# A change to a kernel

A Trainium2 kernel in Tile for eight cores. Each change is traced through the code before it is run; then its result is given, and at the end why.

## The inputs

From the reference program:

~~~python
kernel_name = 'mk_perceiver_d1_seqx_r4_191c13'
~~~

The reference program's inputs, by name, type and shape, before any split over the cores:

~~~text
x: bfloat16 [128, 32, 1024]
ctx_1024: bfloat16 [128, 257, 256]
mask_SxS2_ff0: bfloat16 [32, 257]
L0_attn_Lambda_ri: bfloat16 [64, 2]
L0_attn_p_ri: bfloat16 [64, 2]
L0_attn_q_ri: bfloat16 [64, 2]
L0_attn_Vc_ri: bfloat16 [64, 64, 2]
L0_attn_Ct_ri: bfloat16 [1, 64, 2]
L0_attn_Bp: bfloat16 [64, 1]
L0_attn_D: bfloat16 [1]
L0_attn_log_step: bfloat16 [1]
L0_ffn_A_w: bfloat16 [512, 1024]
L0_ffn_B_w: bfloat16 [1024, 512]
L0_ffn_Wq_w: bfloat16 [16, 1024]
L0_ffn_keys: bfloat16 [64, 16]
~~~

## The kernel

This version passes the check below. Parts that the changes do not touch are left out, as marked.

~~~python
import numpy as np
import ml_dtypes
import concourse.bass as bass
import concourse.tile as tile
from concourse import mybir
from concourse.kernels.custom_comms.operand import DstId, get_peer_info, remote_transfer
from concourse.libnrt import PhysicalAddress
A = mybir.AluOpType
F = mybir.ActivationFunctionType
AX = mybir.AxisListType
f32 = mybir.dt.float32
bf16 = mybir.dt.bfloat16
PSUM = bass.MemoryType.PSUM
NB = 16
NT = 4
EPS = 1e-5
def input_shard_spec():
    c = ("core_a", "core_b", "hbm")
    return {"x": (c, None, None), "ctx_1024": (c, None, None),
            "L0_ffn_A_w": (c, None), "L0_ffn_B_w": (c, None)}
def _consts():
    p = np.arange(128)
    ident = np.eye(128)
    onehot = (np.arange(256)[None, :] % 32 == p[:, None] % 32).astype(float)
    col = np.arange(32)
    indk = np.zeros((128, 4, 2, 32))
    for bi in range(4):
        for h in range(2):
            indk[:, bi, h, :] = col[None, :] == (bi * 8 + h * 4 + p[:, None] // 32)
    cb = np.concatenate([ident, onehot, indk.reshape(128, 256), np.kron(np.eye(4), np.eye(32)[::-1])], axis=1)
    k = np.arange(1024)
    phi = np.pi * k / 1024
# ... lines 33 to 49 left out
def kernel(tc, ins, outs):
    nc = tc.nc
    V, S, T, G = nc.vector, nc.scalar, nc.tensor, nc.gpsimd
# ... lines 53 to 59 left out
    with ExitStack() as es:
        sb1 = es.enter_context(tc.tile_pool(name="sb1", bufs=1))
        sb2 = es.enter_context(tc.tile_pool(name="sb2", bufs=2))
        sb3 = es.enter_context(tc.tile_pool(name="sb3", bufs=3))
        pmm = es.enter_context(tc.tile_pool(name="pmm", bufs=1, space=PSUM))
        pff = es.enter_context(tc.tile_pool(name="pff", bufs=1, space=PSUM))
        p1 = es.enter_context(tc.tile_pool(name="p1", bufs=1, space=PSUM))
        dr = es.enter_context(tc.tile_pool(name="dr", bufs=1, space=bass.MemoryType.DRAM))
        banks = es.enter_context(ExitStack())
        psc = banks.enter_context(tc.tile_pool(name="psc", bufs=2, space=PSUM))
        pq4 = None
        every = sb1.tile([128, 7, NT, 1024], bf16, name="every")
        wall = sb1.tile([128, 8, 1024], bf16, name="wall")
        xf = x[:, :, :].flatten_outer_dims()
        xt = [sb1.tile([128, 1024], bf16, name=f"x{t}") for t in range(NT)]
        cn = []
        def load_ctx(t, parts, extra=None):
            c = sb1.tile([128, 4, 2, 256], bf16, name=f"ctx{t}", tag="cx", bufs=3)
            cn.append(c)
            n = 4 // parts
            for i in range(parts):
                nc.sync.dma_start(
                    out=c[:, i * n:(i + 1) * n].rearrange("p b c f -> p b (c f)"),
                    in_=ctx[t * 4 + i * n:t * 4 + (i + 1) * n, 0:256, :].rearrange("b (p c) f -> p b (c f)", c=2))
                if extra is not None and i == 0:
                    nc.sync.dma_start(out=extra[:], in_=mask[:, :].unsqueeze(0).broadcast_to([4, 32, 257]))
        prm_b = sb1.tile([64, 6], bf16, name="prm_b")
        lam_b = sb1.tile([64, 2], bf16, name="lam_b")
        vc_b = sb1.tile([64, 64, 2], bf16, name="vc_b")
        bp_b = sb1.tile([64, 64], bf16, name="bp_b")
        ls_b = sb1.tile([64, 1], bf16, name="ls_b")
        d_b = sb1.tile([1, 1], bf16, name="d_b")
        cb = sb1.tile([128, 768], bf16, name="cb")
        cf = sb1.tile([128, 640], f32, name="cf")
        ck = sb1.tile([128, 129], f32, name="ck")
        ar = sb1.tile([128, 2], f32, name="ar")
        arall = sb1.tile([128, 8, 2], f32, name="arall")
        warm = sb1.tile([1, 1], f32, name="warm")
        V.memset(warm[:], 0.0)
        v256 = sb1.tile([32, NT, 33], bf16, name="v256")
        V.memset(v256[:], 1.0)
        ctl = sb1.tile([NB, 256], bf16, name="ctl")
        nc.scalar.dma_start(out=xt[0][:, 512:1024], in_=xf[0:128, 512:1024])
        S.activation(warm[:], warm[:], F.Exp)
        nhalf = sb1.tile([128, 1], f32, name="nhalf")
        V.memset(nhalf[:], -0.5)
        mrep = sb1.tile([128, 257], bf16, name="mrep")
# ... lines 107 to 119 left out
        def load_v256(eng, t):
            eng.dma_start(
                out=v256[:, t, 0:32],
                in_=ctx[t * 4:t * 4 + 4, 256, :].rearrange("b (g d) -> b g d", d=32))
        load_v256(nc.gpsimd, 0)
        ident = cb[:, 0:128]
        onehot = cb[:, 128:384]
        flip = cb[:, 640:768]
        indk = cb[:, 384:640].rearrange("p (b h c) -> p b h c", b=4, h=2)
        a_s = sb1.tile([80, 1024], bf16, name="a_s")
        b_s = sb1.tile([128, 512], bf16, name="b_s")
        ky = sb1.tile([64, 80], bf16, name="ky")
# ... lines 132 to 138 left out
        nc.sync.dma_start(out=a_s[64:80], in_=ins["L0_ffn_Wq_w"][:, :])
        nc.sync.dma_start(out=ky[:, 64:80], in_=ins["L0_ffn_keys"][:, :])
        nc.sync.dma_start(out=b_s[:], in_=ins["L0_ffn_B_w"][:, :])
        for t in range(2, NT):
            nc.sync.dma_start(out=xt[t][:], in_=xf[t * 128:(t + 1) * 128, :])
            load_ctx(t, 1)
        v33 = [sb1.tile([128, 4, 2, 8, 33], bf16, name=f"v33_{t}") for t in range(2)]
        for t in range(2):
            V.memset(v33[t][:, :, :, :, 32:33], 1.0)
        V.memset(ky[:, 0:64], 0.0)
        mz = sb1.tile([128, 32], bf16, name="mz")
        V.memset(mz[:], 0.0)
        mrows = [sb1.tile([128, 128], bf16, name=f"mrow{i}") for i in range(2)]
        for m in mrows:
            V.memset(m[:], 0.0)
        crow = sb1.tile([128, 1024], bf16, name="crow")
        V.memset(crow[:], 0.0)
        k256 = sb1.tile([128, 2, NB], bf16, name="k256")
        def tail_keys():
            V.tensor_copy(mz[0:32, :], mrep[0:32, 256:257].broadcast_to([32, 32]))
            ptl = p1.tile([128, 2, NB], bf16, name="ptl", tag="tr")
            for h in range(2):
                T.transpose(ptl[:, h], ctl[:, h * 128:(h + 1) * 128], ident[0:NB, 0:NB])
            V.tensor_copy(k256[:], ptl[:])
        kd = sb1.tile([128, NT, 4, 2, 32], bf16, name="kd")
        vd = sb1.tile([32, 2, 4, 8, 33], bf16, name="vd")
        def tails_k(t):
            for h in range(2):
                (V if t == 0 else G).tensor_tensor(
                    kd[:, t, :, h, :], indk[:, :, h, :],
                    k256[:, h, t * 4:t * 4 + 4].unsqueeze(2).broadcast_to([128, 4, 32]), A.mult)
        def tails_v(t):
            G.tensor_tensor(
                vd[:, t % 2].rearrange("p b g e -> p (b g) e"),
                ident[0:32, 0:32].unsqueeze(2).broadcast_to([32, 32, 33]),
                v256[:, t, :].unsqueeze(1).broadcast_to([32, 32, 33]), A.mult)
        def rstd_of(mv, name, scale=1.0):
            ve = sb3.tile([128, 2], f32, name=name, tag="rstd")
            if scale == 1.0:
                V.tensor_scalar(ve[:, 0:1], mv[:, 1:2], EPS, None, A.add)
            else:
                V.tensor_scalar(ve[:, 0:1], mv[:, 1:2], EPS, scale, A.add, A.mult)
            G.tensor_tensor(ve[:, 1:2], ve[:, 0:1], nhalf[:], A.pow)
            return ve[:, 1:2]
        def stats(src, name):
            st = sb3.tile([128, 2, 6], f32, name=name + "s", tag="bst")
            for i in range(2):
                V.bn_stats(st[:, i], src[:, i * 512:(i + 1) * 512])
            mv = sb3.tile([128, 2], f32, name=name + "m", tag="bmv")
            V.bn_aggr(mv[:], st[:])
            return mv
        rcs = sb1.tile([128, 16, 8], f32, name="rcs")
        xp, qT, et, kT, ex, an, x1T = {}, {}, {}, {}, {}, {}, {}
        qs = {}
        def q_stats(t):
            if t == 0:
                mv = stats(xt[t], f"q{t}")
                rs = rstd_of(mv, f"qr{t}", 32.0)
            xp[t] = sb2.tile([128, 2, 4, 4, 32], bf16, name="xp", bufs=3)
            for h in range(2):
                (V if t == 0 else G).tensor_copy(xp[t][:, h], xt[t][:, h * 512:(h + 1) * 512].rearrange("p (g r d) -> p r g d", g=4, r=4))
            if t:
                mv = stats(xt[t], f"q{t}")
                rs = rstd_of(mv, f"qr{t}", 32.0)
            qs[t] = (mv, rs)
        def q_norm(t):
            mv, rs = qs[t]
            qn = sb2.tile([128, 1024], bf16, name="qn", bufs=1)
            V.tensor_scalar(qn[:], xp[t][:].rearrange("p h r g d -> p (h r g d)"), mv[:, 0:1], rs, A.subtract, A.mult)
            qs[t] = qn
        def q_trans(t):
            pq = p1.tile([128, 2, 4, 128], bf16, name="pq", tag="tr")
            qv = qs[t][:].rearrange("p (h r k) -> p h r k", h=2, r=4)
            for h in range(2):
                for r in range(4):
                    T.transpose(pq[:, h, r], qv[:, h, r], ident)
            qT[t] = sb2.tile([128, 2, 4, 128], bf16, name="qT")
            V.tensor_copy(qT[t][:], pq[:])
        def q_tail(t, safe=False):
            pe = p1.tile([32, 128], f32, name="pe", tag="tr")
# ... lines 219 to 227 left out
            et[t] = sb2.tile([32, 128], bf16, name="et")
            S.activation(et[t][:], pe[:], F.Exp)
        def keys(i):
            t, bi = divmod(i, 4)
            pk = p1.tile([128, 2, 256], bf16, name="pk", tag="tr")
            for h in range(2):
                for c in range(2):
                    T.transpose(pk[:, h, c * 128:(c + 1) * 128], cn[t][:, bi, c, h * 128:(h + 1) * 128], ident)
            kT[i] = sb2.tile([128, 2, 256], bf16, name="kT", bufs=3)
            V.tensor_copy(kT[i][:], pk[:])
        def vals(i):
            t, bi = divmod(i, 4)
            G.tensor_copy(v33[t % 2][:, bi, :, :, 0:32], cn[t][:, bi].rearrange("p c (g d) -> p c g d", d=32))
        pss = {}
        def scores(i, safe=False):
            t, bi = divmod(i, 4)
            ps = [psc.tile([128, 2, 2, 2, 128], f32, name="ps") for _ in range(2)]
# ... lines 245 to 265 left out
        def expo(i, gp):
            e = sb3.tile([128, 2, 2, 2, 128], bf16, name="e", bufs=4)
            S.activation(e[:], pss[i][gp][:], F.Exp)
            ex[i, gp] = e
        nmT = {}
        place = select = None
        def max_setup():
            nonlocal place, select
            place = sb1.tile([8, 56], bf16, name="place")
            V.memset(place[:], 0.0)
            V.tensor_copy(place[:, 24:32], ident[0:8, 0:8])
            select = sb1.tile([128, 8, 128], bf16, name="select", tag="s4a")
            V.tensor_copy(select[:], ident[:, 0:8].unsqueeze(2).broadcast_to([128, 8, 128]))
        def maxes(i):
            t, bi = divmod(i, 4)
            qb = sb1.tile([128, 2, 4, 32], bf16, name="qb", tag="s4b")
            V.tensor_copy(qb[:], qT[t][:, :, :, bi * 32:bi * 32 + 32])
            m8 = sb1.tile([128, 8], f32, name="m8", tag="s4c")
            for h in range(2):
                for g in range(4):
                    lo = 32 * g
                    pm = p1.tile([128, 257], f32, name="pmax", tag="pv")
# ... lines 288 to 293 left out
                    T.matmul(pm[:, 0:256], lhsT=lq, rhs=kT[i][lo:lo + 32, h, :], start=False, stop=False,
                             skip_group_check=True)
                    T.matmul(pm[:, 256:257], lhsT=lq, rhs=k256[lo:lo + 32, h, i:i + 1], start=False, stop=True,
                             skip_group_check=True)
                    V.tensor_reduce(m8[:, 4 * h + g:4 * h + g + 1], pm[:], AX.X, A.max)
            mb = sb1.tile([128, 8], bf16, name="m8b", tag="s4d")
            V.tensor_scalar(mb[:], m8[:], -1.0, None, A.mult)
            pt = p1.tile([8, 128], bf16, name="pmt", tag="tr")
            T.transpose(pt[:], mb[:], ident)
            nmT[i] = sb1.tile([128, 128], bf16, name=f"nmT{bi}", tag=f"nmT{bi}")
            V.memset(nmT[i][:], 0.0)
            V.tensor_copy(nmT[i][0:8, :], pt[:])
        pvs = {}
        def values(i, gp):
            t, bi = divmod(i, 4)
            if gp == 0:
                pv = pvs[i] = p1.tile([128, 8, 33], f32, name="pv", tag="pv")
                T.matmul(pv[:], lhsT=et[t][:], rhs=vd[:, t % 2, bi], start=True, stop=False, skip_group_check=True)
            pv = pvs[i]
            for g2 in range(2):
                for h in range(2):
                    g = h * 4 + gp * 2 + g2
                    for c in range(2):
                        T.matmul(pv[:, g, :], lhsT=ex[i, gp][:, g2, h, c, :], rhs=v33[t % 2][:, bi, c, g, :],
                                 start=False, stop=(gp == 1 and g2 == 1 and h == 1 and c == 1),
                                 skip_group_check=True)
            if gp == 0:
                return
            rc = rcs[:, i]
            V.reciprocal(rc, pv[:, :, 32])
            an[i] = sb1.tile([128, 8, 32], bf16, name=f"an{bi}", tag=f"an{bi}", bufs=2)
            V.tensor_tensor(an[i][:], pv[:, :, 0:32], rc.unsqueeze(2).broadcast_to([128, 8, 32]), A.mult)
        toep = sb1.tile([128, 1024], bf16, name="toep")
        def s4_gen():
            cosn, sinn, cosc = ck[:, 0:64], ck[:, 64:128], ck[:, 128:129]
            ec = cf[:, 0:256].rearrange("p (o i) -> p o i", o=16)
            dc, ds, tri = cf[:, 256:384], cf[:, 384:512], cf[:, 512:640]
            eye2 = sb1.tile([64, 128], f32, name="eye2", tag="s4d")
            G.tensor_copy(eye2[:].rearrange("p (c j) -> p c j", c=2),
                          ident[0:64, 0:64].unsqueeze(1).broadcast_to([64, 2, 64]))
            w = sb1.tile([64, 128], f32, name="s4w")
            G.tensor_tensor(w[:].rearrange("p (c j) -> p c j", c=2),
                            vc_b[:].rearrange("p j c -> p c j"),
                            bp_b[:].unsqueeze(1).broadcast_to([64, 2, 64]), A.mult)
            X = sb1.tile([64, 2, 2], f32, name="s4X")
            Y = sb1.tile([64, 2, 2], f32, name="s4Y")
            V.tensor_reduce(Y[:, 0, :], w[:].rearrange("p (c j) -> p c j", c=2), AX.X, A.add)
            G.tensor_copy(X[:], prm_b[:, 0:4].rearrange("p (a c) -> p a c", a=2))
            G.tensor_copy(Y[:, 1, :], prm_b[:, 4:6])
            prm = sb1.tile([64, 20], f32, name="prm")
            t1 = sb1.tile([64, 2, 2, 2], f32, name="s4t1")
            t2 = sb1.tile([64, 2, 2, 2], f32, name="s4t2")
            for i, tt in ((0, t1), (1, t2)):
                G.tensor_tensor(tt[:].rearrange("p a b c -> p a (b c)"),
                                X[:, :, i:i + 1].broadcast_to([64, 2, 4]),
                                Y[:].rearrange("p b c -> p (b c)").unsqueeze(1).broadcast_to([64, 2, 4]), A.mult)
            vm = prm[:, 0:16].rearrange("p (m a b c) -> p m a b c", m=2, a=2, b=2)
            G.tensor_tensor(vm[:, 0, :, :, 0], t1[:, :, :, 0], t2[:, :, :, 1], A.add)
            G.tensor_tensor(vm[:, 0, :, :, 1], t1[:, :, :, 1], t2[:, :, :, 0], A.subtract)
            G.tensor_copy(vm[:, 1, :, :, 0], vm[:, 0, :, :, 1])
            G.tensor_scalar(vm[:, 1, :, :, 1], vm[:, 0, :, :, 0], -1.0, None, A.mult)
            G.tensor_scalar(prm[:, 16:17], lam_b[:, 0:1], -1.0, None, A.mult)
            G.tensor_copy(prm[:, 17:18], lam_b[:, 1:2])
            ex = sb1.tile([64, 1], f32, name="s4ex")
            S.activation(ex[:], ls_b[:], F.Exp, scale=-1.0)
            G.tensor_scalar(prm[:, 18:19], ex[:], 2.0, None, A.mult)
            yield
            kpad = dr.tile([1, 1536], bf16, name="kpad")
            nc.sync.dma_start(out=kpad[:, 0:512], in_=crow[1:2, 0:512])
            pp = pmm.tile([128, 19], f32, name="pp", tag="mm")
            T.matmul(pp[:], lhsT=eye2[:], rhs=prm[:, 0:19], start=True, stop=True)
            pm = sb1.tile([128, 19], f32, name="pm")
            V.tensor_copy(pm[:], pp[:])
            a = sb1.tile([128, 64], f32, name="s4a")
            b = sb1.tile([128, 64], f32, name="s4b")
            c = sb1.tile([128, 64], f32, name="s4c")
            d = sb1.tile([128, 64], f32, name="s4d")
            V.tensor_scalar(a[:], cosn, pm[:, 16:17], None, A.mult)
            V.tensor_scalar(c[:], cosn, pm[:, 17:18], None, A.mult)
            V.scalar_tensor_tensor(b[:], sinn, pm[:, 18:19], c[:], A.mult, A.subtract)
            V.tensor_tensor(d[:], a[:], a[:], A.mult)
            V.tensor_tensor(c[:], b[:], b[:], A.mult)
            V.tensor_tensor(d[:], d[:], c[:], A.add)
            V.reciprocal(c[:], d[:])
            V.tensor_tensor(a[:], a[:], c[:], A.mult)
            V.tensor_tensor(b[:], b[:], c[:], A.mult)
            yield
            pt = pmm.tile([128, 8], f32, name="pt", tag="mm")
            for ab, part in ((a, slice(0, 8)), (b, slice(8, 16))):
                for h in range(2):
                    lo = 64 * h
                    T.matmul(pt[lo:lo + 64, :], lhsT=ab[lo:lo + 64, :], rhs=pm[lo:lo + 64, part],
                             start=(ab is a), stop=(ab is b), skip_group_check=True)
            ts = sb1.tile([128, 8], f32, name="s4ts")
            V.tensor_copy(ts[:], pt[:])
            z = sb1.tile([128, 14], f32, name="s4z")
            D, N, M, Q, W = (z[:, 2 * j:2 * j + 2] for j in range(5))
            G.tensor_scalar(D, ts[:, 6:8], cosc, None, A.mult)
            G.tensor_scalar(Q, ts[:, 2:4], ts[:, 4:5], None, A.mult)
            G.tensor_scalar(D[:, 0:1], D[:, 0:1], 1.0, None, A.add)
            G.tensor_scalar(W, ts[:, 2:4], ts[:, 5:6], None, A.mult)
            G.tensor_tensor(M, D, D, A.mult)
            G.tensor_tensor(N[:, 0:1], W[:, 1:2], Q[:, 0:1], A.subtract)
            G.tensor_tensor(z[:, 10:11], M[:, 0:1], M[:, 1:2], A.add)
            G.tensor_tensor(N[:, 1:2], W[:, 0:1], Q[:, 1:2], A.add)
            V.reciprocal(z[:, 11:12], z[:, 10:11])
            G.tensor_scalar(Q, N, D[:, 0:1], None, A.mult)
            G.tensor_scalar(W, N, D[:, 1:2], None, A.mult)
            G.tensor_tensor(z[:, 12:13], z[:, 11:12], cosc, A.mult)
            G.tensor_tensor(M[:, 0:1], W[:, 1:2], Q[:, 0:1], A.subtract)
            G.tensor_tensor(M[:, 1:2], W[:, 0:1], Q[:, 1:2], A.add)
            G.tensor_scalar(M, M, z[:, 12:13], None, A.mult)
            G.tensor_tensor(ar[:], M, ts[:, 0:2], A.subtract)
            inc = cc.remote_dma_broadcast_einops(arall[:], ar[:], remote_sem=cc.sems[3 * NT + 6],
                                                 repeat="R p f -> S p R f")
            cc.wait_inc(cc.sems[3 * NT + 6], inc, acquire=[arall[:]])
            yield
            pb = sb1.tile([128, 16, 16], f32, name="s4pb")
            V.tensor_tensor(pb[:], ec, arall[:].rearrange("p a b -> p (a b)").unsqueeze(1).broadcast_to([128, 16, 16]),
                            A.mult)
            bs = sb1.tile([128, 16], f32, name="s4bs")
            V.tensor_reduce(bs[:], pb[:], AX.X, A.add)
            yield
            pkk = p1.tile([128, 8], f32, name="pkk", tag="tr")
            T.matmul(pkk[:], lhsT=dc, rhs=bs[:, 0:8], start=True, stop=False)
            T.matmul(pkk[:], lhsT=ds, rhs=bs[:, 8:16], start=False, stop=True)
            ks = sb1.tile([128, 8], f32, name="ks")
            V.tensor_copy(ks[:], pkk[:])
            V.tensor_tensor(ks[0:1, 0:1], ks[0:1, 0:1], d_b[:], A.add)
            kb = sb1.tile([128, 8], bf16, name="kb")
            V.tensor_copy(kb[:], ks[:])
            nc.sync.dma_start(out=kpad[0, 512:1536].rearrange("(p e) -> p e", e=8), in_=kb[:])
            base = kpad[:]
            hank = sb1.tile([128, 1024], bf16, name="hank", tag="s4d")
            for g in range(4):
                src = bass.AP(base.tensor, base.offset + 512 - 31 - 128 * g, [[1, 32], [1, 1024]])
                nc.sync.dma_start(out=hank[32 * g:32 * g + 32, :], in_=src)
            cs = sb1.tile([128, 4, 8], f32, name="cs")
            G.tensor_copy(cs[:, 0], kb[:])
            for j, st in enumerate((1, 2, 4)):
                G.tensor_copy(cs[:, j + 1, 0:st], cs[:, j, 0:st])
                G.tensor_tensor(cs[:, j + 1, st:8], cs[:, j, st:8], cs[:, j, 0:8 - st], A.add)
            yield
            pc = p1.tile([128, 1], f32, name="pc", tag="pv")
            T.matmul(pc[:], lhsT=tri, rhs=cs[:, 3, 7:8], start=True, stop=True)
            cr = sb1.tile([128, 1], f32, name="cr")
            S.copy(cr[:], pc[:])
            crb = sb1.tile([128, 8], bf16, name="crb")
            G.tensor_scalar(crb[:], cs[:, 3], cr[:], None, A.add)
            nc.sync.dma_start(out=crow[0:1, :].rearrange("a (p e) -> a p e", e=8), in_=crb[:])
            for h in range(2):
                ph = (p1 if h else pmm).tile([128, 512], f32, name="ph", tag="tr" if h else "mm")
                T.matmul(ph[:], lhsT=flip, rhs=hank[:, h * 512:(h + 1) * 512], start=True, stop=True)
                (V.tensor_copy if h else S.copy)(toep[:, h * 512:(h + 1) * 512], ph[:])
        def conv(po, lhs, h, last=True, part=None):
            n = 0 if part != 1 else 1
            for hh in range(h + 1) if part is None else (part,):
                for r in range(4):
                    off = 512 * (h - hh) - 32 * r
                    if off >= 0:
                        o, w = po[:, :], toep[:, off:off + 512]
                    else:
                        o, w = po[:, -off:512], toep[:, 0:512 + off]
                    T.matmul(o, lhsT=lhs(hh, r), rhs=w, start=(n == 0), stop=(last and hh == h and r == 3),
                             skip_group_check=True)
                    n += 1
        mine = sb1.tile([128, 1024], bf16, name="mine")
        wT = sb1.tile([128, 8, 64], bf16, name="wT")
        def a_rhs(m):
            return wall[:, :, m * 64:(m + 1) * 64]
        def b_rhs(n, h):
            return wall[:, 4 * h:4 * h + 4, 512 + n * 128:512 + (n + 1) * 128]
        def weights_gen():
            am = sb1.tile([80, 1], f32, name="am")
            V.tensor_scalar(mine[0:80], a_s[:], -1.0 / 1024, None, A.mult, A.add, accum_out=am[:])
            V.tensor_scalar(a_s[:], a_s[:], am[:], None, A.add)
            yield
            pw = pff.tile([128, 8, 64], bf16, name="pwa", tag="ff")
            for m in range(8):
                T.transpose(pw[:, m], a_s[0:64, m * 128:(m + 1) * 128], ident[0:64, 0:64])
            V.tensor_copy(mine[:, 0:512], pw[:].rearrange("p j n -> p (j n)"))
            yield
            pw = pff.tile([128, 4, 128], bf16, name="pwb", tag="ff")
            for n in range(4):
                T.transpose(pw[:, n], b_s[:, n * 128:(n + 1) * 128], ident)
            V.tensor_scalar(mine[:, 512:1024], pw[:].rearrange("p j n -> p (j n)"), 2.0, None, A.mult)
            yield
            inc = cc.remote_dma_broadcast_einops(wall[:], mine[:], remote_sem=cc.sems[3 * NT + 5],
                                                 repeat="R p f -> S p R f")
            cc.wait_inc(cc.sems[3 * NT + 5], inc, acquire=[wall[:]])
            pk = p1.tile([80, 64], bf16, name="pkey", tag="tr")
            T.transpose(pk[:], ky[:], ident[0:64, 0:64])
            kyT = sb1.tile([80, 64], bf16, name="kyT")
            V.tensor_copy(kyT[64:80], pk[64:80])
            yield
            pw = pff.tile([128, 8, 64], f32, name="pwt", tag="ff")
            for m in range(8):
                T.matmul(pw[:, m], lhsT=a_s[64:80, m * 128:(m + 1) * 128], rhs=kyT[64:80, :], start=(m == 0),
                         stop=(m == 7), skip_group_check=True)
            V.tensor_copy(wT[:], pw[:])
        x2s, st2s = {}, {}
        def rest1(t):
            x1 = sb2.tile([128, 2, 4, 128], bf16, name="x1T")
            xv = xp[t][:].rearrange("p h r g d -> p h r (g d)")
            for h in range(2):
                px = pmm.tile([128, 4, 128], f32, name="px", tag="mm")
                for r in range(4):
                    T.matmul(px[:, r, :], lhsT=xv[:, h, r], rhs=ident, start=(r == 0), stop=False,
                             skip_group_check=True)
                for bi in range(4):
                    T.matmul(px[:, :, bi * 32:bi * 32 + 32],
                             lhsT=an[4 * t + bi][:, h * 4:h * 4 + 4, :],
                             rhs=ident.rearrange("p (r s) -> p r s", r=4), start=False, stop=(bi == 3),
                             skip_group_check=True)
                S.copy(x1[:, h], px[:])
                yield
            x1s = sb2.tile([128, 1024], bf16, name="x1s", bufs=2)
            st = sb3.tile([128, 2, 6], f32, name="c_st", tag="bst")
            for h in range(2):
                pi = pmm.tile([128, 512], f32, name="pi", tag="mm")
                pv_ = pi[:].rearrange("p (g r d) -> p r g d", g=4, r=4)
                for r in range(4):
                    T.matmul(pv_[:, r], lhsT=x1[:, h, r, :], rhs=ident.rearrange("p (g d) -> p g d", g=4),
                             start=(r == 0), stop=(r == 3), skip_group_check=True)
                S.copy(x1s[:, h * 512:(h + 1) * 512], pi[:])
                V.bn_stats(st[:, h], x1s[:, h * 512:(h + 1) * 512])
                if h == 0:
                    yield
            mv = sb3.tile([128, 2], f32, name="c_mv", tag="bmv")
            V.bn_aggr(mv[:], st[:])
            mb = sb2.tile([128, 1], bf16, name="mb")
            V.tensor_scalar(mb[:], mv[:, 0:1], -1.0, None, A.mult)
            rs = rstd_of(mv, f"cr{t}")
            yield
            x2 = x2s[t] = sb2.tile([128, 1024], bf16, name="x2", bufs=2)
            st2 = sb3.tile([128, 2, 6], f32, name="f_st", tag="bst2", bufs=2)
            for h in range(2):
                p = pmm.tile([128, 512], f32, name="po", tag="mm")
                conv(p, lambda hh, r: x1[:, hh, r, :], h, last=False, part=0)
                if h == 0:
                    mean_row(t, mb)
                yield
                if h == 1:
                    conv(p, lambda hh, r: x1[:, hh, r, :], h, last=False, part=1)
                T.matmul(p[:], lhsT=mrows[t % 2][:], rhs=crow[:, h * 512:(h + 1) * 512], start=False, stop=True,
                         skip_group_check=True)
                V.scalar_tensor_tensor(x2[:, h * 512:(h + 1) * 512], p[:], rs, x1s[:, h * 512:(h + 1) * 512],
                                       A.mult, A.add)
                V.bn_stats(st2[:, h], x2[:, h * 512:(h + 1) * 512])
                if h == 0:
                    yield
            st2s[t] = st2
        def rest1_last(t):
            x1 = sb2.tile([128, 2, 4, 128], bf16, name="x1T")
            xv = xp[t][:].rearrange("p h r g d -> p h r (g d)")
            for h in range(2):
                px = pq4.tile([128, 4, 128], f32, name="pxl", tag="qb" if h else "qa")
                for r in range(4):
                    T.matmul(px[:, r, :], lhsT=xv[:, h, r], rhs=ident, start=(r == 0), stop=False,
                             skip_group_check=True)
                for bi in range(4):
                    T.matmul(px[:, :, bi * 32:bi * 32 + 32],
                             lhsT=an[4 * t + bi][:, h * 4:h * 4 + 4, :],
                             rhs=ident.rearrange("p (r s) -> p r s", r=4), start=False, stop=(bi == 3),
                             skip_group_check=True)
                (V.tensor_copy if h else S.copy)(x1[:, h], px[:])
            yield
            x1s = sb2.tile([128, 1024], bf16, name="x1s", bufs=2)
            st = sb3.tile([128, 2, 6], f32, name="c_st", tag="bst")
            for h in range(2):
                pi = pq4.tile([128, 512], f32, name="pil", tag="qd" if h else "qc")
                pv_ = pi[:].rearrange("p (g r d) -> p r g d", g=4, r=4)
                for r in range(4):
                    T.matmul(pv_[:, r], lhsT=x1[:, h, r, :], rhs=ident.rearrange("p (g d) -> p g d", g=4),
                             start=(r == 0), stop=(r == 3), skip_group_check=True)
                S.copy(x1s[:, h * 512:(h + 1) * 512], pi[:])
            for h in range(2):
                V.bn_stats(st[:, h], x1s[:, h * 512:(h + 1) * 512])
            mv = sb3.tile([128, 2], f32, name="c_mv", tag="bmv")
            V.bn_aggr(mv[:], st[:])
            mb = sb2.tile([128, 1], bf16, name="mb")
            V.tensor_scalar(mb[:], mv[:, 0:1], -1.0, None, A.mult)
            rs = rstd_of(mv, f"cr{t}")
            yield
            po = [pq4.tile([128, 512], f32, name="pol", tag=q) for q in ("qa", "qb")]
            conv(po[0][:], lambda hh, r: x1[:, hh, r, :], 0, last=False, part=0)
            yield
            conv(po[1][:], lambda hh, r: x1[:, hh, r, :], 1, last=False, part=0)
            yield
# ... lines 583 to 585 left out
            x2 = x2s[t] = sb2.tile([128, 1024], bf16, name="x2", bufs=2)
# ... lines 587 to 592 left out
        def rest2_end(t, send, bank):
            x2 = x2s[t]
            half = [slice(0, 512), slice(512, 1024)]
            u2T = sb2.tile([128, 8, 128], bf16, name="u2T", bufs=2)
            for h in range(2):
                pu = bank["pu"][h]([128, 4, 128], bf16, name="pul")
                for m in range(4):
                    T.transpose(pu[:, m], x2[:, (4 * h + m) * 128:(4 * h + m + 1) * 128], ident)
                S.copy(u2T[:, 4 * h:4 * h + 4], pu[:])
            yield
# ... lines 603 to 605 left out
            s0 = sb2.tile([128, 64], f32, name="s0")
            S.copy(s0[:], psr[:])
            st2 = st2s.get(t)
            if st2 is None:
                st2 = sb3.tile([128, 2, 6], f32, name="f_st", tag="bst2", bufs=2)
                for h in range(2):
                    V.bn_stats(st2[:, h], x2[:, half[h]])
            mv2 = sb3.tile([128, 2], f32, name="f_mv", tag="bmv2", bufs=2)
# ... lines 614 to 622 left out
            zg = sb2.tile([128, 64, 8], bf16, name="zg")
            zf = zg[:].rearrange("p e k -> p (e k)")
            zT = sb2.tile([128, 4, 128], bf16, name="zT")
# ... lines 626 to 633 left out
            for h in own:
                T.matmul(pf[h][:], lhsT=ident, rhs=x2[:, half[h]], start=True, stop=False, skip_group_check=True)
            for q in range(2):
                pzt = bank["pzt"][q]([128, 2, 128], bf16, name="pztl")
                for n in range(2):
                    T.transpose(pzt[:, n], zf[:, (2 * q + n) * 128:(2 * q + n + 1) * 128], ident)
                (V.tensor_copy if q else S.copy)(zT[:, 2 * q:2 * q + 2], pzt[:])
            yield
            o = sb2.tile([128, 1024], bf16, name="o")
# ... lines 643 to 656 left out
        def mean_row(t, mb, copy=V.tensor_copy):
            pm_ = p1.tile([1, 128], f32, name="pmean", tag="tr")
            T.matmul(pm_[:], lhsT=mb[:], rhs=ident, start=True, stop=True)
            copy(mrows[t % 2][0:1, :], pm_[:])
        def gate(s0, rs2):
            r8 = sb2.tile([128, 16], f32, name="r8")
            s1 = sb2.tile([128, 64], f32, name="s1")
            s2 = sb2.tile([128, 64], f32, name="s2")
            nm = sb2.tile([128, 4], f32, name="nm")
            V.max(r8[:, 0:8], s0[:])
            V.scalar_tensor_tensor(nm[:, 0:1], r8[:, 0:1], -1.0, rs2, A.mult, A.mult)
            eg = sb2.tile([128, 64], f32, name="eg")
# ... lines 669 to 672 left out
            gt = sb2.tile([128, 64], f32, name="gt")
            V.scalar_tensor_tensor(gt[:], s2[:], -3e38, eg[:], A.is_le, A.mult, accum_out=nm[:, 1:2])
            V.reciprocal(nm[:, 2:3], nm[:, 1:2])
            V.tensor_tensor(nm[:, 3:4], nm[:, 2:3], rs2, A.mult)
            return r8, gt, nm[:, 3:4]
        def rest2(t, send):
            x2 = x2s[t]
            u2T = sb2.tile([128, 8, 128], bf16, name="u2T", bufs=2)
            pu = pff.tile([128, 8, 128], bf16, name="pu", tag="ff")
            for m in range(8):
                T.transpose(pu[:, m], x2[:, m * 128:(m + 1) * 128], ident)
            S.copy(u2T[:, 0:4], pu[:, 0:4])
            V.tensor_copy(u2T[:, 4:8], pu[:, 4:8])
            mv2 = sb3.tile([128, 2], f32, name="f_mv", tag="bmv2", bufs=2)
            V.bn_aggr(mv2[:], st2s[t][:])
            rs2 = rstd_of(mv2, f"fr{t}")
            yield
            psr = pff.tile([128, 64], f32, name="psr", tag="ff")
            for m in range(8):
                T.matmul(psr[:], lhsT=u2T[:, m], rhs=wT[:, m], start=(m == 0), stop=(m == 7))
            s0 = sb2.tile([128, 64], f32, name="s0")
            V.tensor_copy(s0[:], psr[:])
            yield
            r8, gt, scale = gate(s0, rs2)
            pz = pff.tile([128, 512], f32, name="pz", tag="ff")
            for m in range(4):
                T.matmul(pz[:].rearrange("p (r e) -> p r e", r=8), lhsT=u2T[:, m], rhs=a_rhs(m), start=(m == 0), stop=False)
            yield
            for m in range(4, 8):
                T.matmul(pz[:].rearrange("p (r e) -> p r e", r=8), lhsT=u2T[:, m], rhs=a_rhs(m), start=False, stop=(m == 7))
            zg = sb2.tile([128, 64, 8], bf16, name="zg")
            V.scalar_tensor_tensor(zg[:], pz[:].rearrange("p (e k) -> p e k", k=8), scale,
                                   gt[:].unsqueeze(2).broadcast_to([128, 64, 8]), A.mult, A.mult)
            yield
            zf = zg[:].rearrange("p e k -> p (e k)")
            pzt = pff.tile([128, 4, 128], bf16, name="pzt", tag="ff")
            for n in range(4):
                T.transpose(pzt[:, n], zf[:, n * 128:(n + 1) * 128], ident)
            zT = sb2.tile([128, 4, 128], bf16, name="zT")
            V.tensor_copy(zT[:], pzt[:])
            yield
            o = sb2.tile([128, 1024], bf16, name="o")
            for h in range(2):
                pf = pff.tile([128, 512], f32, name="pf", tag="ff")
                for n in range(4):
                    T.matmul(pf[:].rearrange("p (r e) -> p r e", r=4), lhsT=zT[:, n], rhs=b_rhs(n, h), start=(n == 0), stop=(n == 3))
                V.tensor_tensor(o[:, h * 512:(h + 1) * 512], pf[:], x2[:, h * 512:(h + 1) * 512], A.add)
                yield
            send(t, o, slice(0, 2), t)
        of = out[:, :, :].flatten_outer_dims().rearrange("(r t p) (h f) -> t p r h f", r=8, p=128, h=2)
        late = []
        total = []
        flags = sb1.tile([128, 8, 1], f32, name="flags")
        redo = nc.dram_tensor("redo", [8, 128, NT * 1024], bf16, kind="Internal")
        phys = {}
        for k in range(128):
            pa = PhysicalAddress.from_phys(k)
            phys[pa.to_logical()] = pa
        with tc.collective(replica_groups=[list(range(8))], shared_outs=[every[:], flags[:], redo[:], wall[:], arall[:]], sems=3 * NT + 7) as cc, \
                tc.manual_schedule():
            def send(t, o, h, k):
                cols = slice(0, 1024) if isinstance(h, slice) else slice(h * 512, (h + 1) * 512)
                pat = of[t].rearrange("p r h f -> p r (h f)")[:, :, cols]
                if k == 0:
                    cc.wait_entry_barrier(synchronizes=[every[:]])
                for arm in tc.SwitchCoreId([mybir.EngineType.Pool], n=128):
                    rank = arm.logical % 8
                    base = arm.logical - rank
                    if rank:
                        peer = get_peer_info(arm.pa, phys[base])
                        cc.remote_dma_fused([remote_transfer(
                            dst_ids=[DstId(rid=phys[base].rid, pnc=phys[base].pnc)],
                            dma_engine_mask=peer.peer_dma_mask, remote_sem=cc.sems[3 * k + (rank > 2) + (rank > 5)].sem,
                            src=o[:, cols], dst=every[:, rank - 1, t, cols])])
                late.append((k, pat, o[:, cols], every[:, :, t, cols]))
            def store():
                while late:
                    k, pat, own, got = late.pop(0)
                    for arm in tc.SwitchCoreId([mybir.EngineType.Pool, mybir.EngineType.SP], n=128):
                        if arm.logical % 8 == 0:
                            nc.sync.dma_start(out=pat[:, 0], in_=own)
                            for far, (lo, hi) in enumerate(((1, 3), (3, 6), (6, 8))):
                                inc = sum(get_peer_info(phys[arm.logical + q], arm.pa).peer_dma_mask.bit_count()
                                          for q in range(lo, hi))
                                cc.wait_inc(cc.sems[3 * k + far], inc, acquire=[got[:, lo - 1:hi - 1]])
                                nc.sync.dma_start(out=pat[:, lo:hi], in_=got[:, lo - 1:hi - 1])
            def nxt(it):
                return next(it, None)
            s4 = s4_gen()
            wts = weights_gen()
            q_stats(0)
            q_norm(0)
            keys(0)
            nxt(s4)
            q_trans(0)
            vals(0)
            r1 = r2 = iter(())
            s4_at = {(0, 4), (1, 3), (3, 1), (3, 4), (6, 1)}
            wts_at = {1, 2, 3, 4, 5}
            def s4_step(i, p):
                if (i, p) in s4_at:
                    nxt(s4)
            for i in range(17):
                t, bi = divmod(i, 4)
                live = i < 16
                if live:
                    scores(i)
                if i == 0:
                    tail_keys()
                    tails_k(0)
                    tails_v(0)
                s4_step(i, 1)
                if live:
                    expo(i, 0)
                nxt(r1)
                if live:
                    expo(i, 1)
                if i + 1 < 16:
                    keys(i + 1)
                    vals(i + 1)
                nxt(r2)
                if bi == 1 and t + 1 < NT:
                    q_norm(t + 1)
                if 1 <= i <= 16:
                    values(i - 1, 0)
                s4_step(i, 3)
                if bi == 1:
                    for _ in r1:
                        pass
                    r1 = rest1(t - 1) if 1 <= t <= 4 else iter(())
                nxt(r1)
                if 1 <= i <= 16:
                    values(i - 1, 1)
                s4_step(i, 4)
                if bi == 2 and t < NT - 1:
                    q_trans(t + 1)
                if bi == 1:
                    for _ in r2:
                        pass
                    r2 = rest2(t - 2, send) if 2 <= t <= 5 else iter(())
                nxt(r2)
                if i in wts_at:
                    nxt(wts)
                if bi == 0 and t < NT:
                    q_tail(t)
                if bi == 0 and t + 1 < NT:
                    q_stats(t + 1)
                if bi == 3 and t + 1 < NT:
                    tails_k(t + 1)
                    tails_v(t + 1)
                if bi == 2:
                    store()
            banks.close()
            pq4 = banks.enter_context(tc.tile_pool(name="pq4", bufs=1, space=PSUM))
            def bank(pool, tag):
                return lambda shape, dtype, name: pool.tile(shape, dtype, name=name, tag=tag)
            mm, ff, tr, pvb = bank(pmm, "mm"), bank(pff, "ff"), bank(p1, "tr"), bank(p1, "pv")
            qa, qb, qc, qd = (bank(pq4, q) for q in ("qa", "qb", "qc", "qd"))
            ra = rest1_last(3)
            nxt(ra)
            nxt(r1)
            nxt(ra)
            nxt(r2)
            store()
            r2 = rest2_end(2, send, dict(pu=(ff, mm), psr=tr, pz=ff, pzt=(tr, tr), pf=(pvb, mm)))
            rl = rest2_end(3, send, dict(pu=(qc, qd), psr=tr, pz=qa, pzt=(qc, qd), pf=(qb, ff)))
            nxt(ra)
            nxt(r2)
            nxt(ra)
            c1 = sb1.tile([128, 128], f32, name="c1", tag="s4a")
            c2 = sb1.tile([128, 128], f32, name="c2", tag="s4b")
            bad = sb1.tile([128, 2], f32, name="bad")
            rf = rcs[:].rearrange("p i g -> p (i g)")
            V.tensor_scalar(c1[:], rf, 1e-15, None, A.is_ge)
            V.scalar_tensor_tensor(c2[:], rf, 1e15, c1[:], A.is_le, A.mult, accum_out=bad[:, 0:1])
            V.tensor_scalar(bad[:, 0:1], bad[:, 0:1], -1.0, 128.0, A.mult, A.add)
            on = sb1.tile([128, 128], f32, name="on", tag="s4c")
            G.memset(on[:], 1.0)
            nxt(r2)
            nxt(ra)
            pb = p1.tile([128, 1], f32, name="pbad", tag="tr")
            T.matmul(pb[:], lhsT=on[:], rhs=bad[:, 0:1], start=True, stop=True)
            V.tensor_copy(bad[:, 1:2], pb[:])
            inc = cc.remote_dma_broadcast_einops(flags[:], bad[:, 1:2], remote_sem=cc.sems[3 * NT + 3],
                                                 repeat="R p f -> S p R f")
            cc.wait_inc(cc.sems[3 * NT + 3], inc, acquire=[flags[:]])
            nxt(r2)
            nxt(ra)
            nxt(r2)
            nxt(rl)
            nxt(r2)
            nxt(r2)
            fm = sb1.tile([128, 1], f32, name="fm")
            V.tensor_reduce(fm[:], flags[:].rearrange("p r f -> p (r f)"), AX.X, A.max)
            fi = sb1.tile([128, 1], mybir.dt.int32, name="fi")
# ... lines 868 to 879 left out
            psc = banks.enter_context(tc.tile_pool(name="psc2", bufs=2, space=PSUM))
# ... lines 881 to 904 left out
                    def resend(t, o, h, k):
                        return cc.remote_dma_broadcast_einops(
                            redo[:, :, t * 1024:(t + 1) * 1024], o[:], remote_sem=cc.sems[3 * NT + 4],
                            repeat="R p f -> S R p f")
# ... lines 909 to 917 left out
~~~

## The check

Each version is built for the chip and then run in the instruction-level simulator with its race detector on. The run must end, and the outputs must be finite and agree with the reference within bounds. A version can fail by a data race, a semaphore race, a deadlock, NaN or inf, wrong values, a read of memory that it has not written, or a refusal by the build. The simulator fills memory that was never written with NaN and refuses most reads of bytes that still belong to an earlier tile. Tile gives a tile its slot at its first write; tiles of one tag take their slots in the order in which the code first writes them, while other ready work may be reordered; a deadlock over slots is found when the kernel is built. The race detector takes semaphore waits and drains, with what follows from them, as order. Queue order serves between TensorE's matmuls and transposes, except in the row-tile case below; on another engine it does not order a compute instruction's write after an earlier compute instruction's read, whatever the distance. It also counts as data races, when nothing orders them, two engines on one PSUM bank and 32-partition quadrant, reads included; two matmuls from different row tiles of one tiling mode into one bank and quadrant; and two Pool instructions in which different Q7 cores both read or both write the same 16 partitions, the cores being counted from each operand's start partition. A wait on an engine's compute instruction covers its earlier compute instructions. Most reads of SBUF or PSUM bytes last written under another tensor's name are refused, padding included.

## Change 1, to the kernel above

~~~diff
--- before.py
+++ after.py
@@ -396,10 +396,9 @@
             G.tensor_tensor(N[:, 0:1], W[:, 1:2], Q[:, 0:1], A.subtract)
             G.tensor_tensor(z[:, 10:11], M[:, 0:1], M[:, 1:2], A.add)
             G.tensor_tensor(N[:, 1:2], W[:, 0:1], Q[:, 1:2], A.add)
-            V.reciprocal(z[:, 11:12], z[:, 10:11])
             G.tensor_scalar(Q, N, D[:, 0:1], None, A.mult)
             G.tensor_scalar(W, N, D[:, 1:2], None, A.mult)
-            G.tensor_tensor(z[:, 12:13], z[:, 11:12], cosc, A.mult)
+            G.tensor_tensor(z[:, 12:13], cosc, z[:, 10:11], A.divide)
             G.tensor_tensor(M[:, 0:1], W[:, 1:2], Q[:, 0:1], A.subtract)
             G.tensor_tensor(M[:, 1:2], W[:, 0:1], Q[:, 1:2], A.add)
             G.tensor_scalar(M, M, z[:, 12:13], None, A.mult)
@@ -468,10 +467,13 @@
             V.tensor_scalar(mine[0:80], a_s[:], -1.0 / 1024, None, A.mult, A.add, accum_out=am[:])
             V.tensor_scalar(a_s[:], a_s[:], am[:], None, A.add)
             yield
-            pw = pff.tile([128, 8, 64], bf16, name="pwa", tag="ff")
+            pw = pff.tile([128, 9, 64], bf16, name="pwa", tag="ff")
+            T.transpose(pw[0:80, 8], ky[:], ident[0:64, 0:64])
             for m in range(8):
                 T.transpose(pw[:, m], a_s[0:64, m * 128:(m + 1) * 128], ident[0:64, 0:64])
-            V.tensor_copy(mine[:, 0:512], pw[:].rearrange("p j n -> p (j n)"))
+            V.tensor_copy(mine[:, 0:512], pw[:, 0:8].rearrange("p j n -> p (j n)"))
+            kyT = sb1.tile([80, 64], bf16, name="kyT")
+            V.tensor_copy(kyT[64:80], pw[64:80, 8])
             yield
             pw = pff.tile([128, 4, 128], bf16, name="pwb", tag="ff")
             for n in range(4):
@@ -481,11 +483,6 @@
             inc = cc.remote_dma_broadcast_einops(wall[:], mine[:], remote_sem=cc.sems[3 * NT + 5],
                                                  repeat="R p f -> S p R f")
             cc.wait_inc(cc.sems[3 * NT + 5], inc, acquire=[wall[:]])
-            pk = p1.tile([80, 64], bf16, name="pkey", tag="tr")
-            T.transpose(pk[:], ky[:], ident[0:64, 0:64])
-            kyT = sb1.tile([80, 64], bf16, name="kyT")
-            V.tensor_copy(kyT[64:80], pk[64:80])
-            yield
             pw = pff.tile([128, 8, 64], f32, name="pwt", tag="ff")
             for m in range(8):
                 T.matmul(pw[:, m], lhsT=a_s[64:80, m * 128:(m + 1) * 128], rhs=kyT[64:80, :], start=(m == 0),
@@ -768,7 +765,7 @@
             vals(0)
             r1 = r2 = iter(())
             s4_at = {(0, 4), (1, 3), (3, 1), (3, 4), (6, 1)}
-            wts_at = {1, 2, 3, 4, 5}
+            wts_at = {1, 2, 3, 5}
             def s4_step(i, p):
                 if (i, p) in s4_at:
                     nxt(s4)
~~~

### Trace

1. Hunks in diff order.
 - Hunk 1, `s4_gen`: the VectorE reciprocal into `z[:, 11:12]` goes, and `z[:, 12:13]` becomes `cosc / z[:, 10:11]` on `G`.
 - Hunk 2, `weights_gen`: `pwa` (pool `pff`, tag "ff") grows to `[128, 9, 64]`. A transpose of `ky` lands in row 8, the copy to `mine` narrows to rows 0:8, and `kyT` is written here.
 - Hunk 3: the `pkey` tile (pool `p1`, tag "tr"), its transpose, its copy and one `yield` go.
 - Hunk 4: `wts_at` becomes `{1, 2, 3, 5}`.

2. Hunk 1, operands. `z` is f32 `[128, 14]`; the five views D, N, M, Q, W are columns 0:2, 2:4, 4:6, 6:8 and 8:10. Column 10 is written by `G.tensor_tensor(z[:, 10:11], M[:, 0:1], M[:, 1:2], A.add)`, two instructions before `Q` is computed. `cosc` is `ck[:, 128:129]`, f32 `[128, 1]`, already used as a scalar by `G.tensor_scalar(D, ts[:, 6:8], cosc, None, A.mult)`. All three new operands are `[128, 1]` in SBUF, starting at partition 0, so Pool touches no PSUM.
 Does anything still read column 11, now unwritten? Its only printed reader was the removed multiply; the later `G.tensor_scalar(M, M, z[:, 12:13], None, A.mult)` takes column 12 only. No NaN enters there.

3. Hunk 1, value and order. Before: (1 / z10) * cosc. After: `in0 = cosc`, `in1 = z10`, op divide, hence cosc / z10. The operand order is right and only rounding differs. The denominator is the same |D|² whose reciprocal was taken before.
 Is the read of z10 ordered after its write? Both are Pool instructions and every operand starts at partition 0, so each Q7 core reads only partitions it wrote; Tile also tracks the dependency and emits the wait. The neighbours `G.tensor_scalar(W, ...)` and `G.tensor_tensor(M[:, 0:1], ...)` write other columns. M is overwritten after `z[:, 10:11]` read it, again Pool after Pool on tracked bytes, as before.
 Is divide legal on Pool? The Trainium skill does not say operation by operation. It describes Pool's `tensor_tensor` as a software loop on the Q7 cores, and the kernel runs `A.pow` through the same instruction in `rstd_of`. This stays a small residual risk of refusal.

4. Hunk 2, size. 9 × 64 × 2 bytes = 1152 bytes per partition, under the 2 KiB bank. Tag "ff" already holds `pu`, 8 × 128 × 2 = 2048 bytes, so the slot does not grow. Row 8 starts at byte 1024 and runs to 1152, inside one bank.

5. Hunk 2, the new transpose. `ky` is `[64, 80]` bf16, so its transpose is `[80, 64]`; `pw[0:80, 8]` is `[80, 64]` bf16, matching. The identity is `ident[0:64, 0:64]`, the 64 partitions of `ky`. The output begins at partition 0.
 The Trainium skill's PSUM page warns that a transpose of 2-byte elements writes pairs as aligned words: 64 elements is even, the step is 1, and byte 1024 is a multiple of 4, so each element lands at its own address. The same page says such transposes never accumulate and that clearing bits leaves data. So the eight following transposes, at bytes 0 to 1023, cannot damage row 8.

6. Could the `ky` transpose and the `a_s` transposes count as different row tiles in one bank? `ky[:]` starts at partition 0 with 64 partitions; `a_s[0:64, ...]` starts at partition 0 with 64 partitions; both use `ident[0:64, 0:64]`. The row tile is one and the same. Queue order between TensorE instructions therefore serves.

7. Who writes `ky` before this earlier read? `V.memset(ky[:, 0:64], 0.0)` and the DMA into `ky[:, 64:80]` are both issued in the setup, before the generator's second segment at i = 2. Together they cover all 80 columns. On the SP queue that DMA stands before `b_s` and before `load_ctx(t, 1)` for t = 2, 3. Tag "cx" has 3 buffers, so ctx3 may have to wait for ctx0, but `ky` is ahead of that wait and cannot be held by it.

8. The two copies. `pw[:, 0:8]` with "p j n -> p (j n)" is stride 64 by 8 rows, contiguous, 512 elements, matching `mine[:, 0:512]`. `kyT[64:80]` takes `pw[64:80, 8]`, 16 partitions by 64, both starting in quadrant 2; rows 64 to 79 were written by the transpose. Rows 80 to 127 of row 8 stay unwritten: does any read reach them? Neither copy does.
 Both readers are on VectorE and wait for TensorE. The next "ff" tile, `pwb`, waits for their release, and no two engines meet on the bank unguarded.

9. Hunk 3. The removed waits belonged to `pkey`: TensorE for the "tr" slot, VectorE for the transpose. Its neighbours in "tr" each write their own tile, and nothing else reads `pk`. `kyT` is now written in segment 1 and read by `rhs=kyT[64:80, :]` in the last segment, a local of the same generator. Its name and shape are unchanged. The matmul's `lhsT=a_s[64:80, ...]` starts at partition 64 too, so the row positions agree.

10. Hunk 4, run by hand. Segments now: 0 (am), 1 (pwa, kyT), 2 (pwb), 3 (broadcast, wait, pwt). Trips: i = 1 runs segment 0, i = 2 segment 1, i = 3 segment 2, i = 4 none, i = 5 segment 3. Four trips for four segments; `wT` is written at i = 5, as before. No segment is lost.

11. The broadcast moves from i = 4 to i = 5. `s4_gen` is advanced before the loop, then at (0,4) and (1,3), the latter issuing the `arall` broadcast; thus `arall` still precedes `wall` on every core. The semaphores are distinct, `3 * NT + 6` and `3 * NT + 5`. `wall` is first read through `a_rhs` in `rest2`, created at `2 <= t` with bi == 1, i = 9. That is four trips later, and `acquire=[wall[:]]` orders it.
 Could the wait block a peer's send? Each core's send comes ahead of its own wait and needs `mine`, finished by segments 1 and 2 at i = 2 and 3. No core's send needs work behind another core's wait, so there is no cycle.

12. Slots near i = 5. "ff" order is pwa, pwb, pwt, then `pu` of `rest2(0)` from i = 9. `rest1(0)`, started at i = 5, uses `pmm` and "tr", not "ff". The `pwt` matmuls need `kyT` and `a_s`, both done by i = 2, and not the wait on `wall`. Nothing closes a loop.

13. The left-out parts of `q_tail`, `scores`, `gate` and the ends are not shown and are not judged. No fault was found on the printed lines. The riskiest new access is the read of `pw[64:80, 8]`, closed by `T.transpose(pw[0:80, 8], ky[:], ident[0:64, 0:64])`, which writes those rows of the same tile. The leftover doubt is the build's acceptance of divide on Pool. The forecast is that the version passes.

Verdict before the run: it passes the check (chance of passing: 86 in 100).

### Result

The version was refused by the build.

~~~text
AssertionError: tensor_tensor on nc.gpsimd: divide with in0 dt.float32, in1 dt.float32 and out dt.float32 has no Pool-engine datapath: with a floating-point out the Pool engine runs only pow, or add, subtract and mult on floating-point inputs (neuron-cc: NCC_IBIR766 "the Pool engine only supports pow/add/subtract/mult for float TensorTensor", or NCC_IXCG966 / NCC_IXCG083 when in0 is a 32- or 64-bit integer); use nc.vector.tensor_tensor
~~~

## Trying a fix

The message says that a Pool `tensor_tensor` with op divide and a floating-point output has no datapath. With float inputs Pool runs only pow, add, subtract and mult. The three dt.float32 in it are `cosc`, `z[:, 10:11]` and `z[:, 12:13]`, from `G.tensor_tensor(z[:, 12:13], cosc, z[:, 10:11], A.divide)` in hunk 1. Steps 3 and 13 held this as a small doubt only, and took `A.pow` in `rstd_of` as support; pow does not vouch for divide. The repair has to supply an engine that divides floats. Moving the one instruction to `V`, as the message proposes, keeps the merged division, whereas a restored reciprocal would undo hunk 1. No other printed line divides on Pool.

~~~diff
--- before.py
+++ after.py
@@ -399,5 +399,5 @@
             G.tensor_scalar(Q, N, D[:, 0:1], None, A.mult)
             G.tensor_scalar(W, N, D[:, 1:2], None, A.mult)
-            G.tensor_tensor(z[:, 12:13], cosc, z[:, 10:11], A.divide)
+            V.tensor_tensor(z[:, 12:13], cosc, z[:, 10:11], A.divide)
             G.tensor_tensor(M[:, 0:1], W[:, 1:2], Q[:, 0:1], A.subtract)
             G.tensor_tensor(M[:, 1:2], W[:, 0:1], Q[:, 1:2], A.add)
~~~

VectorE takes both `[128, 1]` inputs from SBUF at partition 0, so no quadrants differ. Tile tracks `z[:, 10:11]` from Pool and `z[:, 12:13]` back to Pool, the same crossings that the removed reciprocal had. No slot or bank changes. The new risk is a VectorE restriction on divide, against which the message's own advice speaks. The refusal came before any run, so a fault in hunks 2 to 4 may still be hidden, though the trace found none. Chance of passing: 86 in 100.

The patched version stopped with an error in the simulator.

~~~text
concourse.bass_interp.WorkerFailure: Worker process crashed during simulation: 1 (exit code 1), 2 (exit code 1), 3 (exit code 1), 4 (exit code 1), 5 (exit code 1), 6 (exit code 1), 7 (exit code 1), 8 (exit code 1)
Worker 1 raised NotImplementedError: DVE TensorTensor wait:S[Pool_88]>=28 out=[dt.float32@s4z_411_set+12:[[14, 128], [1, 1]]] in=[dt.float32@ck_131_set+128:[[129, 128], [1, 1]], dt.float32@s4z_411_set+10:[[14, 128], [1, 1]]] op=AluOpType.divide  update:S[DVE_88]++1 layer=timed_kernel: divide has no VectorE implementation on trn2 (neuron-cc rejects it); use GpSimd
(The other workers' errors are in this exception's `raised`, and on stderr.)
~~~

### A second try, on top of the first

The run shows that the first try fell short: the build now accepts the instruction, but the simulator has no VectorE divide. All eight workers crashed. Worker 1 names the patched line: in `ck` at column 128, in `z` at column 10, out `z` at column 12. Its advice to use GpSimd meets the first refusal, so `A.divide` serves on neither engine here. The repair has to supply cosc / z10 from accepted ops. Restoring `V.reciprocal` would do, but would bring back the VectorE crossing that hunk 1 removed. The first message admits float pow and mult on Pool, and `rstd_of` uses `A.pow` there. So -1.0 goes into column 13 of `z`, which no printed line uses, z10 to that power into column 11, and its product with `cosc` into column 12.

~~~diff
--- before.py
+++ after.py
@@ -399,5 +399,7 @@
             G.tensor_scalar(Q, N, D[:, 0:1], None, A.mult)
             G.tensor_scalar(W, N, D[:, 1:2], None, A.mult)
-            V.tensor_tensor(z[:, 12:13], cosc, z[:, 10:11], A.divide)
+            G.memset(z[:, 13:14], -1.0)
+            G.tensor_tensor(z[:, 11:12], z[:, 10:11], z[:, 13:14], A.pow)
+            G.tensor_tensor(z[:, 12:13], z[:, 11:12], cosc, A.mult)
             G.tensor_tensor(M[:, 0:1], W[:, 1:2], Q[:, 0:1], A.subtract)
             G.tensor_tensor(M[:, 1:2], W[:, 0:1], Q[:, 1:2], A.add)
~~~

All three instructions stay on Pool with f32 operands from partition 0, so each Q7 core keeps to its own partitions, and Tile orders the reads after the writes. `z` already has 14 columns, so no space is added. z10 is a sum of two squares, a valid base for pow. The risks are slightly different rounding and a fault in hunks 2 to 4, since a completed simulation has not yet been seen. Chance of passing: 88 in 100.

The patched version passed the check.

The run confirms that pow and mult on Pool pass with hunks 2 to 4 in place, which no run tested alone; the patched version was not run on a chip. The patch cures the fault for the check and gives up the single division; restoring the reciprocal was another place. The first try's "Steps 3 and 13" both "took `A.pow`" is false: only step 3 did. Its "an engine that divides floats" was not found on VectorE.

## Why change 1 failed

The deciding rule comes from the two messages: which operations an engine runs is settled operation by operation. Pool has no datapath for a floating-point `tensor_tensor` divide, and the simulator has no VectorE one for trn2, so neither takes this `tensor_tensor` divide of floats. The quotient can be built from accepted operations instead, as a reciprocal and a product in the version before the change, or as a power and a product in the patched one.

Before the change these lines were protected by that split: `V.reciprocal(z[:, 11:12], z[:, 10:11])` on VectorE, then an `A.mult` on Pool.

On a chip. The build refuses this version, so no program exists and nothing reaches a chip.

The trace in hindsight. Step 3 went wrong. It asked "Is divide legal on Pool?", found no rule, and leaned on the kernel's `A.pow`. Pow proves only pow, and a software loop on the Q7 cores does not make every operation available. Step 13 then kept the doubt as a remainder beneath a forecast of a pass.

The printed code gave a hint, though no proof: its Pool `tensor_tensor` calls use only mult, add, subtract and pow, and the reciprocal of this very column was sent to VectorE amid an otherwise Pool chain. Divide had no precedent on either engine in the printed code. The same gap caught the first try, which trusted the build message's "use nc.vector.tensor_tensor".

The patched version keeps the transposes, `kyT` and `wts_at` hunks as they were in the refused one, so for the check they were no fault. No run shows the divide's value or operand order; that part of step 3 stays untested.

To carry over. When an edit puts an operation on Pool that no printed Pool instruction uses, check that exact operation and dtype: for a floating-point `tensor_tensor` out, the builder allows only pow, or add, subtract and mult on floating-point inputs. Check the engine it would be moved to in the same way.
